# A change to a kernel

A Trainium2 kernel in raw Bass. Each change is traced through the code before it is run; then its result is given, and at the end why.

## The inputs

The reference program's inputs, by name, type and shape:

~~~text
L0_attn_hidden_states: float32 [2, 512, 512]
L0_attn_qkv_w: float32 [512, 1536]
L0_attn_qkv_b: float32 [1536]
L0_attn_out_w: float32 [512, 512]
L0_attn_out_b: float32 [512]
L0_ffn_W_gate: float32 [1376, 512]
L0_ffn_W_up: float32 [1376, 512]
L0_ffn_W_down: float32 [512, 1376]
L1_attn_Win: float32 [64, 512]
L1_attn_bin: float32 [64]
L1_attn_ln1_w: float32 [4, 64]
L1_attn_ln1_b: float32 [4, 64]
L1_attn_phz_re: float32 [4, 64]
L1_attn_phz_im: float32 [4, 64]
L1_attn_lc_re: float32 [4, 64]
L1_attn_lc_im: float32 [4, 64]
L1_attn_sc_lin: float32 [4, 64]
L1_attn_ln2_w: float32 [4, 64]
L1_attn_ln2_b: float32 [4, 64]
L1_attn_W1: float32 [4, 256, 64]
L1_attn_b1: float32 [4, 256]
L1_attn_W2: float32 [4, 64, 256]
L1_attn_b2: float32 [4, 64]
L1_attn_lnl_w: float32 [64]
L1_attn_lnl_b: float32 [64]
L1_attn_Wout: float32 [512, 64]
L1_attn_bout: float32 [512]
L1_ffn_w_gate: float32 [8, 170, 64]
L1_ffn_w_up: float32 [8, 170, 64]
L1_ffn_w_down: float32 [8, 64, 170]
~~~

## The kernel

This version passes the check below. Parts that the changes do not touch are left out, as marked.

~~~python
import numpy as np
import concourse.bass as bass
from concourse import mybir
f32 = mybir.dt.float32
f32r = mybir.dt.float32r
bf16 = mybir.dt.bfloat16
ALU = mybir.AluOpType
ACT = mybir.ActivationFunctionType
AX = mybir.AxisListType
P = 128
B, S, E, H = 2, 512, 512, 32
D = E // H
NT = S // P
KC = E // P
FC = 11
GROUPS = 8
PAIRS = 16
# ... lines 18 to 32 left out
S_BANKS = [[(0, 3, 0)], [(0, 2, 0), (0, 0, 384)], [(0, 1, 0), (1, 1, 256)], [(1, 3, 0)], [(1, 2, 0), (1, 0, 384)]]
T_BANKS = [[(0, 0, 0), (0, 0, 1), (0, 0, 2), (0, 0, 3)], [(0, 1, 1), (0, 1, 2), (0, 1, 3), (0, 3, 3)],
# ... lines 35 to 42 stand in the diff
    if kt == 2:
        return 2 * 512 + 256 * hh
    return (3 * hh + (kt > 0)) * 512 + (384 if kt == 3 else 0)
def triple_slot(k):
    return k * 5 * PAIRS // TRIPLES
# ... lines 48 to 51 left out
def down_in(s):
    f = s - (5 * PAIRS + 1)
    return f if 0 <= f < FC else None
def score_in(s):
    return (s // 5, s % 5) if s < 5 * PAIRS else None
def turn_in(s):
    j = s // 5 - 1
    return (j, s % 5) if 0 <= j < PAIRS else None
def stack_in(s):
    j, i = s // 5, s % 5
    return (j // 2 + 1, i) if j % 2 == 1 and i < 4 and j // 2 + 1 < GROUPS else None
def pv_in(s):
    j, i = s // 5, s % 5
# ... lines 65 to 75 stand in the diff
        if ctx_in(s) is not None:
            at["ctx", ctx_in(s)] = len(at)
        if stack_in(s):
# ... lines 79 to 86 stand in the diff
assert TURNS % 2 == 0
U_QKV, U_FFN, U_DOWN, U_OUT = 0, 12, 12 + 2 * FC, 12 + 3 * FC
UNITS = U_OUT + KC
RAW, SPLIT = 4, 5
W_GATE, W_UP, W_DOWN = range(3)
FLAT = OCT * H8 * C1 // P
HCOLS = FC * P
# ... lines 94 to 126 left out
    return seq
# ... lines 128 to 138 stand in the diff
        if offset is None:
            offset = at[0]
            at[0] += (size + 31) // 32 * 32
        return nc.alloc_sbuf_tensor_at(name, shape, dt, offset=BASE + offset)
# ... lines 143 to 151 left out
    out_bias = sb("out_bias", [P, E], f32)
# ... lines 153 to 164 left out
    X = sb("X", [P, NT, E], f32)
# ... lines 166 to 172 left out
    CN = sb("CN", [P, NT, E], f32)
    o_stack = at[0]
# ... lines 175 to 178 left out
    o_pt = at[0]
# ... lines 180 to 189 left out
    sS = sb("sS", [P, 512], f32)
# ... lines 191 to 194 left out
    rstd = sb("rstd", [P, NT], f32)
# ... lines 196 to 203 stand in the diff
    hsh = [sb(f"hsh{n}", [P, S], f32r, offset=o_stack + 4096 * n) for n in range(2)]
    hsl = [sb(f"hsl{n}", [P, S], f32r, offset=o_stack + 4096 * n + 2048) for n in range(2)]
    CTh = sb("CTh", [P, KC, S], f32r, offset=o_p)
    CTl = sb("CTl", [P, KC, S], f32r, offset=o_p + 8192)
# ... lines 208 to 213 left out
    TU = sb("TU", [P, KC, HCOLS], f32r, offset=o_qk + 22528)
    TD = sb("TD", [P, FC, E], f32r, offset=o_h)
    H1 = sb("H1", [P, FC, S], f32, offset=o_pt)
    w1T = sb("w1T", [P, DEPTH, F1], f32, offset=o_pt + 22528)
    w2T = sb("w2T", [P, DEPTH, 2, C1], f32, offset=o_pt + 22528 + 4096)
# ... lines 219 to 224 left out
    woT = sb("woT", [P, E], f32, offset=o_bias)
    bout = sb("bout", [P, E], f32, offset=o_bias + 2048)
    sel = sb("sel", [8, NT, P], f32, offset=o_bias + 4096)
# ... lines 228 to 230 left out
    xn_last = sb("xn_last", [P, NT, E], f32, offset=o_work)
# ... lines 232 to 238 left out
    winH = sb("winH", [P, KC, 192], f32r, offset=o_h + 3072)
# ... lines 240 to 246 stand in the diff
    tr = [bank(f"tr{n}") for n in range(2)]
# ... lines 248 to 254 stand in the diff
    t1, ab1 = st_, wk12b
# ... lines 256 to 261 left out
    x2_stored = sem("x2_stored")
    raw_in = [sem(f"raw_in{n}") for n in range(RAW)]
    hi_done = sem("hi_done")
    unit_ready = sem("unit_ready")
# ... lines 266 to 272 left out
    turned = sem("turned")
    tr_free = [sem(f"tr_free{n}") for n in range(2)]
# ... lines 275 to 292 left out
    ct_hi = sem("ct_hi")
    o_ready = sem("o_ready")
    s_out = sem("s_out")
    dtanh = sem("dtanh")
    comb = sem("comb")
# ... lines 298 to 307 left out
    small1_in = sem("small1_in")
    x20_in = sem("x20_in")
    xb_in = sem("xb_in")
    arranged = sem("arranged")
    out_used = sem("out_used")
# ... lines 313 to 316 left out
    tu_in = sem("tu_in")
# ... lines 318 to 355 left out
    s1_free = sem("s1_free")
# ... lines 357 to 363 stand in the diff
    def block_of(w, i, k, rows, width):
        return (0 if SIGN[i, k] > 0 else P * FLAT) + (i ^ k) * rows * width
    def arrangement():
        out = []
        for w in (W_GATE, W_UP, W_DOWN):
            rows, width = (C1, H8) if w != W_DOWN else (H8, C1)
            pitch = OCT * width if w == W_DOWN else HCOLS
            for i in range(OCT):
                for k in range(0, OCT, 2):
                    o0, o1 = (block_of(w, i, k + x, rows, width) for x in range(2))
                    src = bass.AP(tensor=tern_d[w].tensor, offset=o0, ap=[[width, rows], [o1 - o0, 2], [1, width]])
                    dst = bass.AP(tensor=arr_d[w].tensor, offset=i * rows * pitch + k * width,
# ... lines 376 to 388 left out
    def unit_free(n):
# ... lines 390 to 392 left out
        if u < U_DOWN:
            return f_ready, FU * b + 12 + u - U_FFN + 1
        if u < U_OUT:
            return down_used, FC * b + u - U_DOWN + 1
        return out_used, KC * b + u - U_OUT + 1
    def hi_by_act(n):
# ... lines 399 to 408 stand in the diff
        @block.sync
        def _(sp):
            for dst, src in ((ident[:, :], A["ident"]), (rope[:, :, :, :], A["rope"]),
                             (tb[:, 0:2 * P], A["mask"])):
                sp.dma_start(dst, src).then_inc(const_in, 16)
            sp.dma_start(qkv_bias[:, :], qkvb_d.partition_broadcast(P)).then_inc(const_in, 16)
            sp.dma_start(out_bias[:, :], outb_d.partition_broadcast(P)).then_inc(const_in, 16)
            copies = list(ARRANGE)
            sp.dma_start(X[:, :, :], x_d[0].rearrange("t p e -> p t e")).then_inc(x_in, 16)
            for b in range(B):
                for u in range(UNITS):
                    n = b * UNITS + u
                    if n >= RAW:
                        sp.wait_ge(unit_ready, n - RAW + 1)
                    sp.dma_start(raw[n % RAW][:, :], w_d[u]).then_inc(raw_in[n % RAW], 16)
                    if b == 0 and u == RAW - 1:
                        for w in range(3):
                            sp.dma_start(wc[w][:, :], A["tern_w"][w]).then_inc(wc_in, 16)
                        for dst, src in ((centre_m[:, :], A["centre"]), (seq_mean[:, :], A["seq_mean"]), (vec[:, :], A["vec"]),
                                         (b1v[:, :], A["b1v"])):
                            sp.dma_start(dst, src).then_inc(small_in, 16)
                    if b == 0 and U_FFN + 4 <= u < U_DOWN:
                        if u == U_FFN + 4:
                            sp.wait_ge(tern_stored, 96)
                        for _ in range(6):
                            if copies:
                                sp.dma_start(*copies.pop(0)).then_inc(arranged, 16)
                    if b == 1 and u == 8:
                        sp.wait_ge(comb, 3 * NT)
                        sp.dma_start(x2_d[0].rearrange("t p e -> p t e"), X[:, :, :]).then_inc(x2_stored, 16)
                    if b == 1 and u == U_FFN:
                        sp.wait_ge(x2_stored, 16)
# ... lines 441 to 451 stand in the diff
                b, i = divmod(t, NT)
                sp.wait_ge(fin, 3 * (t + 1))
                sp.dma_start(out[b, i], X2[b][:, i, :]).then_inc(out_stored, 16)
            sp.wait_ge(out_stored, 16 * B * NT)
        @block.gpsimd
        def _(pool):
            nc.gpsimd.memset(half[:, :], -0.5).then_inc(ones_set, 1)
            nc.gpsimd.memset(V[:, :, :], 1.0).then_inc(ones_set, 1)
            def split(n):
                if not hi_by_act(n):
                    pool.wait_ge(raw_in[n % RAW], 16 * (n // RAW + 1))
                    if n >= SPLIT:
                        pool.wait_ge(*unit_free(n - SPLIT))
                    nc.gpsimd.tensor_scalar(Wh[n % SPLIT][:, :], raw[n % RAW][:, :], 1.0, 0.0, ALU.mult, ALU.add).then_inc(hi_done, 1)
                pool.wait_ge(hi_done, n + 1)
                nc.gpsimd.tensor_tensor(Wl[n % SPLIT][:, :], raw[n % RAW][:, :], F32(Wh[n % SPLIT][:, :]),
                                        ALU.subtract).then_inc(unit_ready, 1)
# ... lines 469 to 478 left out
            def stack(b, g):
                for t in range(2):
# ... lines 481 to 487 stand in the diff
                    nc.gpsimd.tensor_scalar(hi, src, 1.0, 0.0, ALU.mult, ALU.add).then_inc(ts_hi, 1)
                    pool.wait_ge(ts_hi, n + 1)
                    nc.gpsimd.tensor_tensor(lo, src, F32(hi), ALU.subtract).then_inc(ts_ready, 1)
            def polar():
                mult, add, sub = ALU.mult, ALU.add, ALU.subtract
# ... lines 493 to 517 left out
            def norm_rstd(k):
                pool.wait_ge(mv_ready, NT * (k + 1))
                nc.gpsimd.tensor_scalar(vep[:, :], mv[:, :, 1], EPS, 1.0, ALU.add, ALU.mult).then_inc(eps_added, 1)
                pool.wait_ge(eps_added, k + 1)
                nc.gpsimd.tensor_tensor(rstd[:, :], vep[:, :], half[:, 0:NT], ALU.pow).then_inc(rstd_ready, 1)
            pool.wait_ge(ones_set, 2)
            norm_rstd(0)
            for b in range(B):
                u0 = UNITS * b
# ... lines 527 to 534 left out
                stack(b, 0)
                done = 13
                for j in range(PAIRS):
                    if j % 2 == 0 and j // 2 + 1 < GROUPS:
                        stack(b, j // 2 + 1)
                    upto = min(U_DOWN, U_FFN + (2 * FC * (j + 2) + PAIRS - 1) // PAIRS)
                    for n in range(done, upto):
# ... lines 542 to 554 stand in the diff
                    pool.wait_ge(h_ready1, 1 + 2 * (l - 2) + 1)
                nc.gpsimd.tensor_scalar(TAB[l % 2][:, :, 0], ph[:, 4:6, l], 1.0, 0.0, mult, add).then_inc(tab_step, 1)
            def table_double(l, e):
# ... lines 558 to 561 left out
                nc.gpsimd.tensor_scalar(tabB[:, :, 0:m], T[:, :, 0:m], T[:, 1, m - 1:m], 1.0, mult, mult).then_inc(tab_step, 1)
# ... lines 563 to 569 stand in the diff
            pool.wait_ge(wout_in, 16)
            nc.gpsimd.tensor_scalar(winH[:, :, :], winR[:, :, :], 1.0, 0.0, mult, add).then_inc(win_hi, 1)
# ... lines 572 to 576 left out
            for n_step, step in enumerate(STEPS1):
# ... lines 578 to 591 left out
                elif step[0] == "var":
# ... lines 593 to 595 left out
                elif step[0] == "centre" and step[1] % 2 == 1 and step[1] // 2 + 2 < DEPTH:
                    l = step[1] // 2 + 2
                    todo += [(l, -1)] + [(l, e) for e in range(9)]
# ... lines 599 to 605 stand in the diff
                    m = nc.tensor.transpose(tr[n % 2][:, c * P:(c + 1) * P], src, ident[:, :])
                m.then_inc(turned, 1)
            def passes(acc, lh, ll, rh, rl, first, last):
                nc.tensor.matmul(acc, lh, rh, start=first, stop=False)
                nc.tensor.matmul(acc, ll, rh, start=False, stop=False)
                return nc.tensor.matmul(acc, lh, rl, start=False, stop=last)
            def unit(b, u):
                n = UNITS * b + u
                return Wh[n % SPLIT], Wl[n % SPLIT]
            def stack_turn(b, g, i):
                t, p = divmod(i, 2)
                pe.wait_ge(ts_ready, 2 * (GROUPS * b + g) + t + 1)
# ... lines 618 to 626 left out
            nc.tensor.matmul(cx[:, 0:3], V[:, 0, 0:P], asum[:, :], start=True, stop=True).then_inc(tot_ready, 1)
            def norm_turn(k):
                pe.wait_ge(xn_ready, NT * (k + 1))
                for kc in range(KC):
                    n = norm_use(k, kc)
                    if n >= 2:
                        pe.wait_ge(tr_free[n % 2], n // 2)
                    for t in range(NT):
                        m = nc.tensor.transpose(tr[n % 2][:, t * P:(t + 1) * P], NORM[k][1][:, t, kc * P:(kc + 1) * P], ident[:, :])
                    m.then_inc(turned, 1)
            norm_turn(0)
            for b in range(B):
                f0 = FU * b
                for t in range(3):
                    for i in range(NT):
                        n = 4 * t + i
                        if n >= 2:
                            pe.wait_ge(f_free, f0 + n - 1)
# ... lines 645 to 661 stand in the diff
                    if score_in(s):
                        j, i = score_in(s)
# ... lines 664 to 671 stand in the diff
                        if n >= 3:
# ... lines 673 to 677 left out
                    if ctx_in(s) is not None:
                        g = ctx_in(s)
                        pe.wait_ge(cu_ready, GROUPS * b + g + 1)
                        turn(b, ("ctx", g), [CU[:, t * P:(t + 1) * P] for t in range(NT)])
                    for triple in triples_in(s):
                        w, kc = divmod(triple, KC)
                        if kc == 0:
                            pe.wait_ge(unit_ready, UNITS * b + U_FFN + w + 1)
                            pe.wait_ge(f_free, f0 + 12 + w - 1)
                        wh, wl = unit(b, U_FFN + w)
                        c = slice(kc * P, (kc + 1) * P)
                        m = passes(fb[w % 2][:, :], wh[:, c], wl[:, c], XNh[:, kc, :], XNl[:, kc, :], kc == 0, kc == KC - 1)
                        if kc == KC - 1:
                            m.then_inc(f_ready, 1)
                    if score_in(s) and s % 5 == 2:
                        pe.wait_ge(s_half, PAIRS * b + j + 1)
# ... lines 694 to 699 stand in the diff
                        pe.wait_ge(unit_ready, UNITS * b + U_DOWN + f + 1)
                        if f == 0:
                            pe.wait_ge(s_free, 5 * PAIRS * (b + 1))
                            pe.wait_ge(f_free, f0 + FU)
                        wh, wl = unit(b, U_DOWN + f)
                        for t in range(NT):
# ... lines 706 to 711 stand in the diff
                        turn(b, ("p", j, i), [PR[j % 2][:, hh, p_off(qt) + kt * P:p_off(qt) + kt * P + P] for hh, kt, qt in T_BANKS[i]])
                    if pv_in(s) and pv_in(s)[1] < NT:
                        g, kt = pv_in(s)
                        gp = PAIRS * b + 2 * g
                        if kt == 0:
                            for x in range(5):
                                pe.wait_ge(*copied(b, ("p", 2 * g + 1, x)))
                            pe.wait_ge(f_free, f0 + 12)
                            if GROUPS * b + g:
                                pe.wait_ge(cu_ready, GROUPS * b + g)
                        for h in range(4):
                            c = t_col(h % 2, kt)
                            m = nc.tensor.matmul(cx[32 * h:32 * h + 32, kt * P:S], V[:, kt, (4 * g + h) * 32:(4 * g + h + 1) * 32],
                                                 PT[(gp + h // 2) % 3][:, c:c + S - kt * P], start=kt == 0, stop=kt == NT - 1,
# ... lines 726 to 756 stand in the diff
                    if u >= 2:
                        pe.wait_ge(g1_free, u - 1)
# ... lines 759 to 765 stand in the diff
                        for x in range(2):
                            last = norm_use(B + b, 2 + x)
                            pe.wait_ge(tr_free[last % 2], last // 2 + 1)
                T, (xh, xl) = (TG, TU)[mm], XN1[b]
                for kc in range(2 * halfway, 2 * halfway + 2):
                    lhs = T[:, kc, f * P:(f + 1) * P]
                    nc.tensor.matmul(fb[mm][:, :], lhs, xh[:, kc, :], start=kc == 0, stop=False)
# ... lines 773 to 787 left out
            for step in STEPS1:
                kind = step[0]
                if kind == "item":
                    it = step[2]
                    if it[0] == "hid":
                        hidden_item(step[1], *it[1:])
# ... lines 794 to 799 stand in the diff
                    pe.wait_ge(comb, 3 * NT * B)
                    for x in range(2):
                        last = norm_use(3, 2 + x)
                        pe.wait_ge(tr_free[last % 2], last // 2 + 1)
                    for b in range(B):
                        cols = slice(64 * (1 - b), 64 * (1 - b) + P)
# ... lines 806 to 820 left out
                elif kind == "rsT":
                    q = step[1]
                    pe.wait_ge(rs_ready, q + 1)
                    nc.tensor.transpose(tr[1][0:8, P:2 * P], rs1[:, :], ident[:, :]).then_inc(rst_ready, 1)
                elif kind == "spread":
                    q = step[1]
                    pe.wait_ge(rt_ready, q + 1)
                    if q == 0:
                        pe.wait_ge(small1_in, 80)
# ... lines 830 to 855 left out
            for t in range(B * NT):
# ... lines 857 to 859 left out
                rows = slice(64 * b, 64 * b + 64)
                nc.tensor.matmul(sc[t % 2][:, :], y2[rows, i * P:(i + 1) * P], woT[rows, :], start=True, stop=True).then_inc(s1_free, 1)
        @block.scalar
        def _(act):
            def copy_out(n, dst):
                act.wait_ge(turned, n + 1)
# ... lines 866 to 872 stand in the diff
                    act.dma_start(F32(T[:, kc, :]), arr_d[w][kc * P:(kc + 1) * P, :]).then_inc(done, 16)
# ... lines 874 to 876 left out
            def norm_hi(k):
                for kc in range(KC):
                    copy_out(norm_use(k, kc), NORM[k][2][0][:, kc, :]).then_inc(xh_ready, 1)
            def split_hi(n):
                act.wait_ge(raw_in[n % RAW], 16 * (n // RAW + 1))
                if n >= SPLIT:
                    act.wait_ge(*unit_free(n - SPLIT))
                act.wait_ge(hi_done, n)
                nc.scalar.activation(Wh[n % SPLIT][:, :], raw[n % RAW][:, :], ACT.Copy).then_inc(hi_done, 1)
            norm_hi(0)
            split_hi(0)
            for b in range(B):
# ... lines 889 to 892 left out
                if b == 0:
                    act.wait_ge(tern_ready, 6)
                    for w in range(3):
                        for x, src in enumerate((wp[w], wm[w])):
                            act.dma_start(tern_d[w][x].rearrange("(p n) -> p n", p=P), F32(src[:, :])).then_inc(tern_stored, 16)
                    act.wait_ge(tern_stored, 96)
                for s in range(SLOTS):
                    if score_in(s):
# ... lines 901 to 907 stand in the diff
                            e = nc.scalar.activation(PR[j % 2][:, hh, p_off(qt):p_off(qt) + w], sc[n % 3][:, c:c + w], ACT.Exp,
                                                     bias=nm[:, j % 2, S_COL[i] + x:S_COL[i] + x + 1], scale=-1.0)
                        e.then_inc(s_free, 1)
                    for w in ffn_units_after(s):
                        if w % 2 == 0:
# ... lines 913 to 917 left out
                                act.wait_ge(mask_ready, 2)
# ... lines 919 to 926 stand in the diff
                        nc.scalar.activation(hsh[f % 2][:, :], HT[:, f, :], ACT.Copy).then_inc(hs_hi, 1)
                    for u in range(U_DOWN, UNITS):
                        if s == DOWN_HI[u - U_DOWN]:
                            split_hi(UNITS * b + u)
                    if turn_in(s) and turn_in(s)[1] in T_BY_ACT:
                        j, i = turn_in(s)
# ... lines 933 to 966 stand in the diff
                    if x == 0:
                        act.wait_ge(*hidden(b, 2 * FC - 2))
# ... lines 969 to 983 stand in the diff
                    _, n, it = step
                    if it[0] == "hid" and it[3] == 0 and it[4] == 1:
# ... lines 986 to 991 left out
                        nc.scalar.activation(t1[:, :], fb[0][:, :], ACT.Tanh, scale=scales[:, 0:1]).then_inc(t1_ready, 1)
# ... lines 993 to 1009 left out
                elif kind == "turn":
                    act.wait_ge(out_used, KC * B)
# ... lines 1012 to 1017 left out
                elif kind == "rsT":
                    q = step[1]
                    act.wait_ge(rst_ready, q + 1)
                    nc.scalar.activation(rT[:, :], tr[1][0:8, P:2 * P], ACT.Copy).then_inc(rt_ready, 1)
# ... lines 1022 to 1040 left out
        def _(dve):
            def minus_hi(n, dst, hi):
# ... lines 1043 to 1049 stand in the diff
            nc.vector.tensor_copy(maskL[:, :], tb[:, 0:P]).then_inc(mask_ready, 1)
            nc.vector.tensor_copy(maskR[:, :], tb[:, P:2 * P]).then_inc(mask_ready, 1)
            def norm_stats(k):
                if k in (1, 2):
                    dve.wait_ge(xb_in, 16 * k)
                elif k == 0:
                    dve.wait_ge(x_in, 16)
                if k:
                    dve.wait_ge(xn_ready, NT * k)
                for t in range(NT):
                    nc.vector.bn_stats(stat[:, t, :], NORM[k][0][:, t, :]).then_inc(stats, 1)
                for t in range(NT):
                    dve.wait_ge(stats, NT * k + t + 1)
                    nc.vector.bn_aggr(mv[:, t, :], stat[:, t, :]).then_inc(mv_ready, 1)
            def norm_rows(k):
                dve.wait_ge(mv_ready, NT * (k + 1))
                dve.wait_ge(rstd_ready, k + 1)
                for t in range(NT):
                    nc.vector.tensor_scalar(NORM[k][1][:, t, :], NORM[k][0][:, t, :], mv[:, t, 0:1], rstd[:, t:t + 1],
                                            ALU.subtract, ALU.mult).then_inc(xn_ready, 1)
            def norm_lo(k):
                for kc in range(KC):
                    dve.wait_ge(xh_ready, KC * k + kc + 1)
                    minus_hi(norm_use(k, kc), NORM[k][2][1][:, kc, :], NORM[k][2][0][:, kc, :])
# ... lines 1074 to 1076 left out
            for b in range(B):
                if b == 0:
                    dve.wait_ge(tot_ready, 1)
                    mean = 1.0 / (OCT * H8 * C1)
                    nc.vector.tensor_scalar(theta[:, 0, :], cx[:, 0:3], mean, 0.5, ALU.mult, ALU.mult).then_inc(theta_ready, 1)
                    nc.vector.tensor_scalar(theta[:, 1, :], cx[:, 0:3], mean, -0.5, ALU.mult, ALU.mult).then_inc(theta_ready, 1)
# ... lines 1083 to 1087 left out
                for t in range(3):
                    for i in range(NT):
# ... lines 1090 to 1099 left out
                        if t == 2:
                            if b == 0 and i == 0:
                                dve.wait_ge(ones_set, 2)
                            nc.vector.tensor_tensor(V[:, i, :].rearrange("p (h c) -> p h c", c=32)[:, :, 0:D],
                                                    acc.rearrange("p (h d) -> p h d", d=D), bias.rearrange("p (h d) -> p h d", d=D),
                                                    ALU.add).then_inc(f_free, 1)
# ... lines 1106 to 1108 left out
                        nc.vector.tensor_tensor(rx[r % 2][:, :], acc, bias, ALU.add).then_inc(f_free, 1)
# ... lines 1110 to 1119 left out
                        nc.vector.tensor_tensor(QK[t][:, :, i, :], r1[r % 2][:, :].rearrange("p (g c) -> p g c", c=64),
                                                r2[:, :].rearrange("p (g c) -> p g c", c=64), ALU.add).then_inc(qk_ready, 1)
                for i in (1, 3):
                    stack_out(b, 0, i)
                for s in range(SLOTS):
                    if score_in(s):
# ... lines 1126 to 1129 left out
                        if i == 2:
                            m = nc.vector.tensor_reduce(nm[:, j % 2, col:col + 2], sc[n % 3][:, :].rearrange("p (a c) -> p a c", a=2),
                                                        AX.X, ALU.min)
                        else:
                            for x, (hh, qt, c) in enumerate(S_BANKS[i]):
                                m = nc.vector.tensor_reduce(nm[:, j % 2, col + x:col + x + 1], sc[n % 3][:, c:c + P * (qt + 1)],
                                                            AX.X, ALU.min)
# ... lines 1137 to 1143 stand in the diff
                            dve.wait_ge(*copied(b, ("ctx", g - 1)))
                        nc.vector.reciprocal(rinv[:, :], c3[:, :, D]).then_inc(rinv_ready, 1)
                        dve.wait_ge(rinv_ready, GROUPS * b + g + 1)
                        nc.vector.tensor_tensor(CN[:, :, g * 64:(g + 1) * 64].rearrange("p t (h d) -> p t h d", d=D),
                                                c3[:, :, 0:D].rearrange("p (t h) d -> p t h d", t=NT),
                                                rinv[:, :].rearrange("p (t h) -> p t h", t=NT).unsqueeze(3).broadcast_to([P, NT, 4, D]),
                                                ALU.mult).then_inc(tr_free[n % 2], 1)
                    for w in ffn_units_after(s):
                        n = FC * b + w // 2
                        dve.wait_ge(f_ready, FU * b + 12 + w + 1)
                        if w % 2 == 0:
# ... lines 1155 to 1157 left out
                            nc.vector.scalar_tensor_tensor(out=ab[:, :], in0=tb[:, :], scalar=1.0, in1=fb[0][:, :],
                                                           op0=ALU.add, op1=ALU.mult).then_inc(f_free, 1)
                        else:
                            dve.wait_ge(*hidden(b, w - 1))
                            nc.vector.tensor_tensor(HT[:, w // 2, :], ab[:, :], fb[1][:, :], ALU.mult)\
# ... lines 1163 to 1170 stand in the diff
                        j, i = turn_in(s)
                        gp = PAIRS * b + j
                        if i == 1 and gp == 0:
# ... lines 1174 to 1197 stand in the diff
                    dve.wait_ge(comb, 3 * n + 1)
                    dve.wait_ge(s_out, n + 1)
                    nc.vector.tensor_tensor(ab[:, :], ab[:, :], sS[:, :], ALU.mult).then_inc(comb, 1)
# ... lines 1201 to 1210 stand in the diff
                ins.then_inc(conv_step, 1)
                dve.wait_ge(conv_step, steps[0])
            dve.wait_ge(comb, 3 * NT * B)
# ... lines 1214 to 1219 left out
            def normed(q):
                dve.wait_ge(rb_ready, q + 1)
                dve.wait_ge(ds_ready, q + 1)
                nc.vector.tensor_tensor(y_[:, :], dS[:, :], tr[0][:, :], ALU.mult).then_inc(y_ready, 1)
                dve.wait_ge(y_ready, q + 1)
            for step in STEPS1:
                kind = step[0]
                if kind == "item":
                    _, n, it = step
                    if it[0] == "hid" and it[4] == 1:
# ... lines 1230 to 1232 left out
                        if mm == 0:
# ... lines 1234 to 1236 left out
                            nc.vector.scalar_tensor_tensor(out=ab1[:, :], in0=t1[:, :], scalar=1.0, in1=fb[0][:, :],
                                                           op0=ALU.add, op1=ALU.mult).then_inc(g1_free, 1)
                        else:
# ... lines 1240 to 1242 left out
                            nc.vector.tensor_tensor(H1[:, f, :], ab1[:, :], fb[1][:, :], ALU.mult).then_inc(g1_free, 1)
                    if it[0] == "down" and it[3] == FC - 1:
                        _, b, pr, f = it
                        for t in range(2):
# ... lines 1247 to 1250 left out
                            nc.vector.scalar_tensor_tensor(out=Ds[b][:, 2 * pr + t, :], in0=t1[:, :], scalar=1.0, in1=dn1[t][:, :],
                                                           op0=ALU.add, op1=ALU.mult).then_inc(ds1_ready, 1)
# ... lines 1253 to 1359 left out
        for kc in range(KC):
# ... lines 1361 to 1392 left out
def kernel(**inputs):
# ... lines 1394 to 1397 left out
    A = {name: nc.dram_tensor(name, a.shape, mybir.dt.from_np(a.dtype), kind="ExternalInput").ap() for name, a in arrays.items()}
# ... lines 1399 to 1402 left out
~~~

## The check

Each version is built for the chip and then run in the instruction-level simulator with its race detector on. The run must end, and the outputs must be finite and agree with the reference within bounds. A version can fail by a data race, a semaphore race, a deadlock, NaN or inf, wrong values, a read of memory that it has not written, or a refusal by the build. The simulator fills memory that was never written with NaN and refuses most reads of bytes that still belong to an earlier tile.

## Change 1, to the kernel above

~~~diff
--- before.py
+++ after.py
@@ -35,8 +35,10 @@
            [(0, 2, 2), (0, 2, 3), (1, 2, 2), (1, 2, 3)],
            [(1, 0, 0), (1, 0, 1), (1, 0, 2), (1, 0, 3)], [(1, 1, 1), (1, 1, 2), (1, 1, 3), (1, 3, 3)]]
 T_BY_ACT = (0, 2, 3)
-SLOTS = 5 * (PAIRS + 3)
+SLOTS = 5 * PAIRS + FC + 1
 TRIPLES = 2 * FC * KC
+LAST_DOWN = 5 * PAIRS + FC
+NORM_STATS, NORM_ROWS, NORM_TURN = 5 * PAIRS + 4, 5 * PAIRS + 6, 5 * PAIRS + 8
 def p_off(qt):
     return P * qt * (qt + 1) // 2
 def t_col(hh, kt):
@@ -65,11 +67,10 @@
     return ((j - 3) // 2, i) if j % 2 == 1 and 3 <= j <= 2 * GROUPS + 1 else None
 def ctx_in(s):
     j, i = s // 5, s % 5
-    return (j - 4) // 2 if j % 2 == 0 and j >= 4 and i == 0 and (j - 4) // 2 < GROUPS else None
+    g = (j - 4) // 2
+    return g if j % 2 == 0 and j >= 4 and i == (1 if g < GROUPS - 1 else 0) and g < GROUPS else None
 def turn_order():
     at = {}
-    for kc in range(KC):
-        at["xn", kc] = len(at)
     for i in range(4):
         at["stack", 0, i] = len(at)
     for s in range(SLOTS):
@@ -79,8 +80,12 @@
             at["stack", *stack_in(s)] = len(at)
         if turn_in(s):
             at["p", *turn_in(s)] = len(at)
-    for kc in range(KC):
-        at["ctxf", kc] = len(at)
+        if s == NORM_TURN:
+            for kc in range(KC):
+                at["xn", kc] = len(at)
+        if s == LAST_DOWN:
+            for kc in range(KC):
+                at["ctxf", kc] = len(at)
     return at
 TURN = turn_order()
 TURNS = len(TURN)
@@ -128,11 +133,11 @@
 def seq_count(seq, name, q):
     return sum(1 for x in seq if x[0] == name and x[1] == q)
 STEPS1 = steps1()
-DOWN_HI = [5 * PAIRS - 4 + n for n in range(FC + KC)]
+DOWN_HI = [min(5 * PAIRS - 3 + n, LAST_DOWN) for n in range(FC + KC)]
 AHEAD, HS = 2, 4
 def down_number(b, pr, f):
     return FC * (2 * b + pr) + f
-def program(nc, A, out, stop_after_block0=False):
+def program(nc, A, out):
     at = [0]
     def sb(name, shape, dt, offset=None):
         size = int(np.prod(shape[1:])) * (2 if dt == bf16 else 4)
@@ -196,8 +201,8 @@
     rinv = sb("rinv", [P, 16], f32)
     assert BASE + at[0] <= nc.sbuf_usable_end, at[0]
     xn_first = sb("xn_first", [P, NT, E], f32, offset=o_h)
-    xn_later = sb("xn_later", [P, NT, E], f32, offset=o_pt)
-    XB = sb("XB", [P, NT, E], f32, offset=o_pt + 8192)
+    xn_later = [sb(f"xn_later{b}", [P, NT, E], f32, offset=o_pt + 10240 * ((PAIRS * (b + 1) - 3) % 3)) for b in range(B)]
+    XB = sb("XB", [P, NT, E], f32, offset=o_stack + 8192)
     rx = [sb(f"rx{n}", [P, E], f32, offset=o_h + 8192 + 2048 * n) for n in range(2)]
     r1 = [sb(f"r1{n}", [P, E], f32, offset=o_h + 12288 + 2048 * n) for n in range(2)]
     r2 = sb("r2", [P, E], f32, offset=o_h + 16384)
@@ -240,7 +245,7 @@
     winL = sb("winL", [P, KC, 192], f32r, offset=o_h + 6144)
     XN1 = [(XNh, XNl), (XMh, XMl)]
     X2 = [X20, X]
-    NORM = [(X, xn_first, XN1[0]), (XB, xn_later, XN1[0]), (XB, xn_later, XN1[0]), (X, xn_last, XN1[1])]
+    NORM = [(X, xn_first, XN1[0]), (XB, xn_later[0], XN1[0]), (XB, xn_later[1], XN1[0]), (X, xn_last, XN1[1])]
     def bank(name):
         return nc.alloc_psum_tensor(name, [P, 512], f32)
     sc = [bank(f"sc{n}") for n in range(3)]
@@ -248,7 +253,7 @@
     cx = bank("cx")
     fb = [bank(f"fb{n}") for n in range(2)]
     dn = [sc[0], sc[1], sc[2], fb[0]]
-    ob = [fb[1], cx]
+    ob = [fb[1], cx, tr[0], tr[1]]
     OUT_TILES = (3, 0, 1, 2)
     dn1 = [sc[2], cx]
     MT, MZ = [tz, z_], [y_, dS]
@@ -357,7 +362,7 @@
     fin = sem("fin")
     scale_ready = sem("scale_ready")
     x_d, w_d, qkvb_d, outb_d = A["x"], A["w0"], A["qkv_b"], A["out_b"]
-    x2_d = out if stop_after_block0 else nc.dram_tensor("x2_scratch", (B, NT, P, E), f32, kind="Internal").ap()
+    x2_d = nc.dram_tensor("x2_scratch", (B, NT, P, E), f32, kind="Internal").ap()
     tern_d = [nc.dram_tensor(f"tern{w}", (2, P * FLAT), f32, kind="Internal").ap() for w in range(3)]
     arr_d = [nc.dram_tensor(f"arranged{w}", shape, f32, kind="Internal").ap() for w, shape in
              enumerate(((E, HCOLS), (E, HCOLS), (HCOLS, E)))]
@@ -399,10 +404,12 @@
         u = n % UNITS
         return u < U_FFN or u >= U_DOWN
     def copied(b, key):
-        n = TURNS * b + TURN[key]
+        n = use(b, key)
         return tr_free[n % 2], n // 2 + 1
     def norm_use(k, kc):
-        return TURNS * k + TURN["xn", kc] if k <= B else TURNS * B + KC + kc
+        return kc if k == 0 else use(k - 1, ("xn", kc)) if k <= B else KC + TURNS * B + kc
+    def use(b, key):
+        return KC + TURNS * b + TURN[key]
     def hidden(b, w):
         return f_free, FU * b + 12 + w + 1
     with nc.Block() as block:
@@ -441,11 +448,6 @@
                         sp.dma_start(X[:, :, :], x_d[1].rearrange("t p e -> p t e")).then_inc(x_in, 16)
             assert not copies
             sp.wait_ge(arranged, 16 * len(ARRANGE))
-            if stop_after_block0:
-                sp.wait_ge(comb, 3 * NT * B)
-                sp.dma_start(x2_d[1].rearrange("t p e -> p t e"), X[:, :, :]).then_inc(x2_stored, 16)
-                sp.wait_ge(x2_stored, 16 * B)
-                return
             sp.wait_ge(proj_ready, 1)
             sp.dma_start(F32(TD[:, :, :]), arr_d[W_DOWN].rearrange("(c p) e -> p c e", p=P)).then_inc(td_in, 16)
             for t in range(B * NT):
@@ -481,7 +483,7 @@
                     n = 2 * (GROUPS * b + g) + t
                     if n >= 2:
                         b0, g0 = divmod(GROUPS * b + g - 1, GROUPS)
-                        pool.wait_ge(turned, TURNS * b0 + TURN["stack", g0, 2 * t + 1] + 1)
+                        pool.wait_ge(turned, use(b0, ("stack", g0, 2 * t + 1)) + 1)
                     src = QK[t][:, g, :, :].rearrange("p t (h d) -> p (t h) d", d=D).unsqueeze(2).broadcast_to([P, 16, 2, D])
                     dst = TS[t][:, :, :].rearrange("p n (a c d) -> p n a c d", a=2, c=2)
                     hi, lo = (dst[:, :, :, 0, :], dst[:, :, :, 1, :]) if t == 0 else (dst[:, :, 0, :, :], dst[:, :, 1, :, :])
@@ -542,13 +544,11 @@
                         split(u0 + n)
                     done = max(done, upto)
                 for n in range(done, UNITS):
+                    if n == U_DOWN + 8:
+                        norm_rstd(b + 1)
                     split(u0 + n)
                 if b == 0:
                     polar()
-                if not (stop_after_block0 and b):
-                    norm_rstd(b + 1)
-            if stop_after_block0:
-                return
             mult, add, sub = ALU.mult, ALU.add, ALU.subtract
             def table_start(l):
                 if l >= 2:
@@ -563,7 +563,7 @@
                 pool.wait_ge(tab_step, base + 2)
                 nc.gpsimd.tensor_tensor(T[:, 0, m:2 * m], tabA[:, 0, 0:m], tabB[:, 1, 0:m], sub).then_inc(tab_step, 1)
                 nc.gpsimd.tensor_tensor(T[:, 1, m:2 * m], tabB[:, 0, 0:m], tabA[:, 1, 0:m], add).then_inc(tab_step, 1)
-            pool.wait_ge(turned, TURNS * (B - 1) + TURN["p", PAIRS - 1, 4] + 1)
+            pool.wait_ge(turned, use(B - 1, ("p", PAIRS - 1, 4)) + 1)
             table_start(0)
             for e in range(9):
                 table_double(0, e)
@@ -599,7 +599,7 @@
         @block.tensor
         def _(pe):
             def turn(b, key, blocks):
-                n = TURNS * b + TURN[key]
+                n = use(b, key)
                 if n >= 2:
                     pe.wait_ge(tr_free[n % 2], n // 2)
                 for c, src in enumerate(blocks):
@@ -645,17 +645,20 @@
                         elif b and n == 0:
                             pe.wait_ge(comb, 3 * NT * (b - 1) + 1)
                         elif b:
-                            pe.wait_ge(s_out, NT * b - 1)
+                            pe.wait_ge(s_out, NT * (b - 1) + 1)
                         for kc in range(KC):
                             if i == 0:
                                 pe.wait_ge(unit_ready, UNITS * b + U_QKV + 4 * t + kc + 1)
                             if n == 0:
-                                pe.wait_ge(*copied(b, ("xn", kc)))
+                                n0 = norm_use(b, kc)
+                                pe.wait_ge(tr_free[n0 % 2], n0 // 2 + 1)
                             wh, wl = unit(b, U_QKV + 4 * t + kc)
                             c = slice(i * P, (i + 1) * P)
                             m = passes(fb[n % 2][:, :], XNh[:, kc, c], XNl[:, kc, c], wh[:, :], wl[:, :], kc == 0, kc == KC - 1)
                             if kc == KC - 1:
                                 m.then_inc(f_ready, 1)
+                if b:
+                    pe.wait_ge(comb, 3 * NT * b)
                 for i in range(4):
                     stack_turn(b, 0, i)
                 for s in range(SLOTS):
@@ -664,8 +667,6 @@
                         g, n = j // 2, 5 * PAIRS * b + s
                         if n == 0:
                             pe.wait_ge(mask_ready, 2)
-                        elif s == 0:
-                            pe.wait_ge(comb, 3 * NT * b)
                         if i == 0:
                             for x in range(4):
                                 pe.wait_ge(*copied(b, ("stack", g, x)))
@@ -694,6 +695,9 @@
                         score(sc[n % 3], q, k, j, *S_BANKS[2][1]).then_inc(s_ready, 1)
                     if stack_in(s):
                         stack_turn(b, *stack_in(s))
+                    if s == LAST_DOWN:
+                        for kc in range(2):
+                            turn(b, ("ctxf", kc), [CN[:, t, kc * P:(kc + 1) * P] for t in range(NT)])
                     if down_in(s) is not None:
                         f = down_in(s)
                         pe.wait_ge(hs_ready, FC * b + f + 1)
@@ -706,6 +710,9 @@
                             c = slice(t * P, (t + 1) * P)
                             m = passes(dn[t][:, :], hsh[f % 2][:, c], hsl[f % 2][:, c], wh[:, :], wl[:, :], f == 0, f == FC - 1)
                         m.then_inc(down_used, 1)
+                    if s == LAST_DOWN:
+                        for kc in range(2, KC):
+                            turn(b, ("ctxf", kc), [CN[:, t, kc * P:(kc + 1) * P] for t in range(NT)])
                     if turn_in(s):
                         j, i = turn_in(s)
                         pe.wait_ge(s_free, 5 * PAIRS * b + 5 * j + (3 if i < 2 else 5))
@@ -726,31 +733,22 @@
                                                  skip_group_check=True)
                         if kt == NT - 1:
                             m.then_inc(pv_done, 1)
+                    if s == NORM_TURN:
+                        norm_turn(b + 1)
                 for kc in range(KC):
-                    pe.wait_ge(*copied(b, ("ctx", GROUPS - 1)))
-                    turn(b, ("ctxf", kc), [CN[:, t, kc * P:(kc + 1) * P] for t in range(NT)])
-                for first in (0, 2):
-                    if first:
-                        if not (stop_after_block0 and b):
-                            norm_turn(b + 1)
-                        pe.wait_ge(s_out, NT * b + 2)
-                    for kc in range(KC):
-                        if not first:
-                            pe.wait_ge(*copied(b, ("ctxf", kc)))
-                            pe.wait_ge(unit_ready, UNITS * b + U_OUT + kc + 1)
-                        wh, wl = unit(b, U_OUT + kc)
-                        for x in range(2):
-                            i = OUT_TILES[first + x]
-                            c = slice(i * P, (i + 1) * P)
-                            m = passes(ob[x][:, :], CTh[:, kc, c], CTl[:, kc, c], wh[:, :], wl[:, :], kc == 0, kc == KC - 1)
-                            if kc == KC - 1 and x == 0:
-                                m.then_inc(o_ready, 1)
-                        if first:
+                    pe.wait_ge(*copied(b, ("ctxf", kc)))
+                    pe.wait_ge(unit_ready, UNITS * b + U_OUT + kc + 1)
+                    wh, wl = unit(b, U_OUT + kc)
+                    for x, i in enumerate(OUT_TILES):
+                        if kc == 0 and x == 2:
+                            pe.wait_ge(*copied(b, ("ctxf", KC - 2)))
+                            pe.wait_ge(*copied(b, ("ctxf", KC - 1)))
+                        c = slice(i * P, (i + 1) * P)
+                        m = passes(ob[x][:, :], CTh[:, kc, c], CTl[:, kc, c], wh[:, :], wl[:, :], kc == 0, kc == KC - 1)
+                        if x == NT - 1:
                             m.then_inc(out_used, 1)
                         elif kc == KC - 1:
                             m.then_inc(o_ready, 1)
-            if stop_after_block0:
-                return
             def hidden_item(n, b, f, mm, halfway):
                 u = 2 * (FC * b + f) + mm
                 if halfway == 0:
@@ -759,7 +757,7 @@
                     elif mm == 0:
                         pe.wait_ge(comb, 3 * NT * (B - 1) + 1)
                     else:
-                        pe.wait_ge(s_out, NT * B - 1)
+                        pe.wait_ge(s_out, NT * (B - 1) + 1)
                     if b == 0 and f == 0:
                         pe.wait_ge((tg_in, tu_in)[mm], 16 * KC)
                     if f == 0 and mm == 0:
@@ -794,6 +792,7 @@
                     else:
                         down_item(*it[1:])
                 elif kind == "turn":
+                    pe.wait_ge(comb, 3 * NT * B)
                     norm_turn(3)
                 elif kind == "proj":
                     pe.wait_ge(win_ready, 1)
@@ -866,7 +865,7 @@
                 return nc.scalar.activation(dst, tr[n % 2][:, :], ACT.Copy)
             def stack_out(b, g, i):
                 t, p = divmod(i, 2)
-                n = TURNS * b + TURN["stack", g, i]
+                n = use(b, ("stack", g, i))
                 copy_out(n, (QS, KS)[t][g % 2][:, p, :]).then_inc(tr_free[n % 2], 1)
             def load_rows(w, T, done, chunks):
                 for kc in chunks:
@@ -901,7 +900,7 @@
                         j, i = score_in(s)
                         n = 5 * PAIRS * b + s
                         if i == 0 and j >= 2:
-                            act.wait_ge(turned, TURNS * b + TURN["p", j - 2, 4] + 1)
+                            act.wait_ge(turned, use(b, ("p", j - 2, 4)) + 1)
                         act.wait_ge(m_ready, n + 1)
                         for x, (hh, qt, c) in enumerate(S_BANKS[i]):
                             w = P * (qt + 1)
@@ -919,8 +918,8 @@
                             nc.scalar.activation(tb[:, :], fb[0][:, :], ACT.Tanh, scale=0.5).then_inc(tanh_ready, 1)
                     if stack_in(s) and stack_in(s)[1] % 2 == 0:
                         stack_out(b, *stack_in(s))
-                    if down_in(s) is not None:
-                        f = down_in(s)
+                    if down_in(s + 1) is not None:
+                        f = down_in(s + 1)
                         act.wait_ge(*hidden(b, 2 * f + 1))
                         if f >= 2:
                             act.wait_ge(down_used, FC * b + f - 1)
@@ -933,34 +932,39 @@
                         gp = PAIRS * b + j
                         if i == 0 and gp >= 3:
                             act.wait_ge(pv_done, (gp - 3) // 2 + 1)
-                        n = TURNS * b + TURN["p", j, i]
+                        n = use(b, ("p", j, i))
                         copy_out(n, PT[gp % 3][:, 512 * i:512 * i + 512]).then_inc(tr_free[n % 2], 1)
                     if pv_in(s) and pv_in(s)[1] == NT:
                         g = pv_in(s)[0]
                         act.wait_ge(pv_done, GROUPS * b + g + 1)
                         if g:
-                            act.wait_ge(turned, TURNS * b + TURN["ctx", g - 1] + 1)
+                            act.wait_ge(turned, use(b, ("ctx", g - 1)) + 1)
                         nc.scalar.activation(CU[:, :], cx[:, :], ACT.Copy).then_inc(cu_ready, 1)
-                        if g == GROUPS - 1 and not (stop_after_block0 and b):
-                            if b:
-                                act.wait_ge(x2_stored, 16)
-                            act.dma_start(XB[:, :, :], (x2_d[0] if b else x_d[1]).rearrange("t p e -> p t e")).then_inc(xb_in, 16)
-                            if b:
-                                load_rows(W_UP, TU, tu_in, range(KC - 1))
-                                for dst, src in ((w1T[:, :, :], A["w1T"]), (w2T[:, :, :, :], A["w2T"]), (woT[:, :], A["woT"]),
-                                                 (sel[:, :, :], A["sel"]), (bout[:, :], A["bout"].partition_broadcast(P))):
-                                    act.dma_start(dst, src).then_inc(small1_in, 16)
-                    if b == B - 1 and s == 5 * PAIRS and not stop_after_block0:
+                    if s == 5 * PAIRS:
+                        if b:
+                            act.wait_ge(x2_stored, 16)
+                        act.dma_start(XB[:, :, :], (x2_d[0] if b else x_d[1]).rearrange("t p e -> p t e")).then_inc(xb_in, 16)
+                    if s == NORM_TURN:
+                        norm_hi(b + 1)
+                    if b == B - 1 and s == LAST_DOWN - 1:
+                        load_rows(W_UP, TU, tu_in, range(KC - 1))
+                        for dst, src in ((w1T[:, :, :], A["w1T"]), (w2T[:, :, :, :], A["w2T"]), (woT[:, :], A["woT"]),
+                                         (sel[:, :, :], A["sel"]), (bout[:, :], A["bout"].partition_broadcast(P))):
+                            act.dma_start(dst, src).then_inc(small1_in, 16)
+                    if s == LAST_DOWN:
+                        for kc in range(KC):
+                            copy_out(use(b, ("ctxf", kc)), CTh[:, kc, :]).then_inc(ct_hi, 1)
+                    if b == B - 1 and s == 5 * PAIRS:
                         act.wait_ge(*copied(b, ("stack", GROUPS - 1, 3)))
                         act.wait_ge(arranged, 16 * len(ARRANGE))
                         load_rows(W_GATE, TG, tg_in, range(KC))
-                for kc in range(KC):
-                    copy_out(TURNS * b + TURN["ctxf", kc], CTh[:, kc, :]).then_inc(ct_hi, 1)
-                if b == B - 1 and not stop_after_block0:
-                    act.wait_ge(turned, TURNS * b + TURN["ctxf", KC - 1] + 1)
+                if b == B - 1:
+                    act.wait_ge(turned, use(b, ("ctxf", KC - 1)) + 1)
                     load_rows(W_UP, TU, tu_in, [KC - 1])
+                if b < B - 1:
+                    split_hi(UNITS * (b + 1))
                 act.wait_ge(down_used, FC * (b + 1))
-                if b == B - 1 and not stop_after_block0:
+                if b == B - 1:
                     act.dma_start(winR[:, :, :], A["win"]).then_inc(wout_in, 16)
                     act.dma_start(X20[:, :, :], x2_d[0].rearrange("t p e -> p t e")).then_inc(x20_in, 16)
                 for x, i in enumerate(OUT_TILES):
@@ -969,15 +973,9 @@
                     else:
                         act.wait_ge(comb, 3 * (NT * b + x - 1) + 1)
                     nc.scalar.activation(tb[:, :], dn[i][:, :], ACT.Tanh, scale=0.25).then_inc(dtanh, 1)
-                    if x == 1 and not (stop_after_block0 and b):
-                        norm_hi(b + 1)
-                        if b < B - 1:
-                            split_hi(UNITS * (b + 1))
                 if b == 0:
                     act.wait_ge(polar_ready, 1)
                     nc.scalar.activation(decay[:, :], ph[:, 7, :], ACT.Tanh).then_inc(decay_ready, 1)
-            if stop_after_block0:
-                return
             for step in STEPS1:
                 kind = step[0]
                 if kind == "item":
@@ -1043,7 +1041,7 @@
                 nc.vector.tensor_tensor(dst, tr[n % 2][:, :], F32(hi), ALU.subtract).then_inc(tr_free[n % 2], 1)
             def stack_out(b, g, i):
                 t, p = divmod(i, 2)
-                n = TURNS * b + TURN["stack", g, i]
+                n = use(b, ("stack", g, i))
                 dve.wait_ge(turned, n + 1)
                 nc.vector.tensor_copy((QS, KS)[t][g % 2][:, p, :], tr[n % 2][:, :]).then_inc(tr_free[n % 2], 1)
             dve.wait_ge(const_in, 80)
@@ -1137,7 +1135,7 @@
                         m.then_inc(m_ready, 1)
                     if ctx_in(s) is not None:
                         g = ctx_in(s)
-                        n = TURNS * b + TURN["ctx", g]
+                        n = use(b, ("ctx", g))
                         dve.wait_ge(turned, n + 1)
                         c3 = tr[n % 2][:, :].rearrange("p (n c) -> p n c", c=32)
                         if g:
@@ -1163,8 +1161,8 @@
                                 .then_inc(f_free, 1)
                     if stack_in(s) and stack_in(s)[1] % 2 == 1:
                         stack_out(b, *stack_in(s))
-                    if down_in(s) is not None:
-                        f = down_in(s)
+                    if down_in(s + 1) is not None:
+                        f = down_in(s + 1)
                         dve.wait_ge(hs_hi, FC * b + f + 1)
                         nc.vector.tensor_tensor(hsl[f % 2][:, :], HT[:, f, :], F32(hsh[f % 2][:, :]), ALU.subtract).then_inc(hs_ready, 1)
                     if turn_in(s) and turn_in(s)[1] not in T_BY_ACT:
@@ -1174,24 +1172,27 @@
                             dve.wait_ge(tern_stored, 96)
                         if i == 1 and gp >= 3:
                             dve.wait_ge(pv_done, (gp - 3) // 2 + 1)
-                        n = TURNS * b + TURN["p", j, i]
+                        n = use(b, ("p", j, i))
                         dve.wait_ge(turned, n + 1)
                         nc.vector.tensor_copy(PT[gp % 3][:, 512 * i:512 * i + 512], tr[n % 2][:, :])\
                             .then_inc(tr_free[n % 2], 1)
-                more = not (stop_after_block0 and b)
-                for kc in range(KC):
-                    dve.wait_ge(ct_hi, KC * b + kc + 1)
-                    minus_hi(TURNS * b + TURN["ctxf", kc], CTl[:, kc, :], CTh[:, kc, :])
-                if more:
-                    norm_stats(b + 1)
-                    norm_rows(b + 1)
+                    if s == NORM_STATS:
+                        norm_stats(b + 1)
+                    if s == NORM_ROWS:
+                        norm_rows(b + 1)
+                    if s == NORM_TURN:
+                        norm_lo(b + 1)
+                    if s == LAST_DOWN:
+                        for kc in range(KC):
+                            dve.wait_ge(ct_hi, KC * b + kc + 1)
+                            minus_hi(use(b, ("ctxf", kc)), CTl[:, kc, :], CTh[:, kc, :])
                 dve.wait_ge(x_in, 16 * (b + 1))
                 for x, i in enumerate(OUT_TILES):
                     n = NT * b + x
-                    dve.wait_ge(*((o_ready, 3 * b + x + 1) if x < 3 else (out_used, KC * (b + 1))))
+                    dve.wait_ge(*((o_ready, (NT - 1) * b + x + 1) if x < NT - 1 else (out_used, KC * (b + 1))))
                     if n:
                         dve.wait_ge(comb, 3 * n)
-                    nc.vector.tensor_tensor(sS[:, :], ob[x % 2][:, :], out_bias[:, :], ALU.add).then_inc(s_out, 1)
+                    nc.vector.tensor_tensor(sS[:, :], ob[x][:, :], out_bias[:, :], ALU.add).then_inc(s_out, 1)
                     dve.wait_ge(dtanh, n + 1)
                     nc.vector.scalar_tensor_tensor(out=ab[:, :], in0=tb[:, :], scalar=1.0, in1=dn[i][:, :],
                                                    op0=ALU.add, op1=ALU.mult).then_inc(comb, 1)
@@ -1201,10 +1202,6 @@
                     dve.wait_ge(comb, 3 * n + 2)
                     nc.vector.scalar_tensor_tensor(out=X[:, i, :], in0=ab[:, :], scalar=0.25, in1=X[:, i, :],
                                                    op0=ALU.mult, op1=ALU.add).then_inc(comb, 1)
-                    if x == 1 and more:
-                        norm_lo(b + 1)
-            if stop_after_block0:
-                return
             steps = [0]
             def step_done(ins):
                 steps[0] += 1
~~~

### Trace

1. The hunks, in order.
 - `SLOTS` goes from 95 to 92; `LAST_DOWN` = 91; `NORM_STATS, NORM_ROWS, NORM_TURN` = 84, 86, 88.
 - `ctx_in` moves to i = 1 for g < 7. `turn_order` drops the leading "xn" and adds "xn" at slot 88 and "ctxf" at 91.
 - `DOWN_HI` becomes min(77 + n, 91). The stop flag goes everywhere.
 - `xn_later` becomes two tensors over `PT`; `XB` moves to `o_stack + 8192`.
 - `ob` gains `tr[0]`, `tr[1]`; `x2_d` is always Internal.
 - `use` replaces the turn arithmetic, offset by KC.
 - Pool runs `norm_rstd(b + 1)` before unit 42 of a block.
 - PE: new s_out and comb waits, ctxf turns at slot 91, `norm_turn` at 88, one output pass over four banks.
 - ACT and DVE: `down_in(s + 1)`, norm and ctxf work moved into slots, XB and TU loads moved.

2. Turn numbering. Do PE and `turn_order` agree? The entries are 4 + 28 stacks, 80 "p", 8 ctx, 4 xn, 4 ctxf = 128, which is even. Before slot 88 there are 32 + 80 + 7 = 119, so xn is 119..122, ctx 7 (slot 90) is 123 and ctxf is 124..127. The first norm uses 0..3, so `use(0, key)` starts at 4. Block 1 ends at 4 + 128 + 127 = 259, and norm 3 starts at KC + 256 = 260. PE's order inside a slot is ctx, stack, p, then norm; ctxf stands alone at 91. The numbering agrees.

3. The removed `pe.wait_ge(*copied(b, ("ctx", GROUPS - 1)))`. Does a ctxf turn read CN too early? In block 0, ctx 7 is use 127 on `tr[1]`. ctxf 0 is use 128 and waits only `tr_free[0] >= 64`, which is use 126. It reads columns 0..127, groups 0 and 1, while ctx 7 writes columns 448..511. ctxf 1 is use 129 and waits `tr_free[1] >= 64`, which is use 127 itself, so ctxf 3 follows the write. The bytes are disjoint, and the early groups were ordered by earlier `tr_free` waits.

4. `XB` at `o_stack + 8192`. Who holds those bytes? Lines 175 to 178 are left out; the stack buffers KS are the likely tenants. ACT issues the load at s = 80 with no new wait in block 0. Its last exp, slot 79, waited `m_ready`, which DVE gives after `s_ready`, so every score matmul has finished reading QS and KS. `hsh` and `hsl` end at `o_stack + 8192`, exactly where XB begins. In block 1 the stack copies rewrite the region after stack turns, which PE issues after `norm_turn(1)` waited `xn_ready`, hence after XB was read.

5. `xn_later`. b = 0: 13 % 3 = 1; b = 1: 29 % 3 = 2. Pair 13 goes with pv group 6, while pv group 7 (slots 85..88) reads pairs 14 and 15, in slots 2 and 0 for b = 0. DVE writes rows at slot 86. Has it seen group 6 finish? At slot 81 (j = 15, i = 1) it waits `pv_done` at (15 - 3)//2 + 1 = 7, or 15 in block 1. That covers groups 0..6. `xn_later[1]` spans `o_pt + 20480` to 28672 and overlaps `w1T` at 22528. ACT loads `w1T` at slot 90, after `norm_hi(2)` at slot 88 waited for all four xn turns. The overlap is ordered.

6. XNh is rewritten at slot 88. The last triple is 87·80//88 = slot 79. PE's xn transposes come after, and the Trainium skill's TensorE page says matmuls start and complete in program order; `turned` therefore implies that the readers are done.

7. Could slots deadlock around `norm_rstd`? Pool reaches n = 42 after split 41. Unit 41's hi half is ACT's at slot 84 and needs down_used 3 (f = 2, PE slot 83). DVE runs stats at 84, after hsl for f = 4, which needs hsh 4 and so down_used 3. XB was issued at 80. DVE at 86 waits rstd, which needs only mv and pool past 41. PE's f = 7 at slot 88 needs unit 41, already split; f = 8 at 89 needs unit 42, split after rstd. ACT at 88 splits unit 45, which needs f = 6 (PE slot 87), then copies xn. DVE at 88 frees `tr`, so xn 2 and 3 proceed.

8. The last slots. ACT 89 copies CU after pv group 7 (slot 88). PE 90 turns ctx 7, then f = 9; DVE 90 does ctx 7, then hsl 10, which needs f = 8 done. PE 91 turns ctxf 0 and 1, runs f = 10, then turns 2 and 3. ACT 91 first splits unit 48, which needs f = 9 (PE slot 90), then copies; DVE frees each. Unit 49's `split_hi` needs f = 10, which does not depend on it. No cycle appears.

9. hsh reuse with `down_in(s + 1)`: f at slot 80 + f waits down_used f - 1, meaning f - 2 is done, the previous user of `hsh[f % 2]`. FFN units end in slot 79, so `hidden(b, 1)` is reachable at 80.

10. Output banks. Before x = 2, PE waits ctxf 2 and 3 copied; their parities are even and odd, so `tr[0]` and `tr[1]` are both drained. `cx` was read by the CU copy, awaited through ctx 7. `fb[1]` is covered by the f_free wait at f = 0. The four interleaved groups lie in four banks, so one start flag does not clear another group's bits, as the Trainium skill's PSUM page describes per bank. o_ready rises 3 per block, and DVE waits 3b + x + 1 for x < 3 and `out_used` for x = 3. The counts match.

11. Reuse afterwards. Block 1's first `fb[1]` needs `s_out >= 1`, and only x = 0 reads `fb[1]`; `fb[0]` waits the first comb. `tr`, `cx` and `sc` are next touched after `comb >= 12` on PE, added ahead of the stack turns; the removed s == 0 wait is subsumed. In the last phase `norm_turn(3)` gains `comb >= 24`. The waits of `down_item` on `cx` are left out; `cx` is now last read at x = 1, earlier than before.

12. TU chunks 0..2 move from slot 89 to 90, after ACT waited for pv group 7; the last chunk waits for ctxf 3 to be turned. The early table work on pool follows split 48, which needs f = 9 at PE slot 90, later than every read of XB and `xn_later[1]`.

13. Weighing. No printed line leaves an unordered access, a miscount or a cycle. The riskiest new access is XB over the stack buffers, closed by ACT's `act.wait_ge(m_ready, n + 1)` at slot 79. Next is ctxf 0 reading CN beside the write of ctx 7, closed by disjoint columns. The residue is the aliasing on left-out allocation lines. The forecast is that the version passes.

Verdict before the run: it passes the check (chance of passing: 79 in 100).

### Result

The version passed the check.

## Why change 1 passed

A near version deadlocked:

~~~text
DeadlockException: Deadlock detected!
simulate(): machine quiescent with 22 timeline(s) still parked — deadlock:
  core 0 I-3125: parked on SemWait { wait: SyncWait { sync_type: semaphore, id: 109, ant_name: Some("unit_ready"), wait_mode: sem_ge_imm, wait_value: Some(35), wait_reg: None }, receive_overhead_ns: 12 }
  core 0 I-378: parked on SemWait { wait: SyncWait { sync_type: semaphore, id: 109, ant_name: Some("unit_ready"), wait_mode: sem_ge_imm, wait_value: Some(35), wait_reg: None }, receive_overhead_ns: 0 }
[cut]
~~~

From that version to this one:

~~~diff
--- before.py
+++ after.py
@@ -546,8 +546,8 @@
                 for n in range(done, UNITS):
                     if n == U_DOWN + 8:
-                            split(u0 + n)
+                        norm_rstd(b + 1)
+                    split(u0 + n)
                 if b == 0:
                     polar()
-                norm_rstd(b + 1)
             mult, add, sub = ALU.mult, ALU.add, ALU.subtract
             def table_start(l):
~~~

The change most easily breaks in Pool's order of `norm_rstd(b + 1)` and the down and output splits. ACT makes the hi half of units 34 to 48. Its `norm_hi(b + 1)` sits at slot 88 and waits for turns that need `rstd`, while `DOWN_HI` puts units 46 to 48 at slots 89 to 91. If Pool computed rstd only after unit 48, ACT would wait on Pool and Pool on ACT (not run). The lines `if n == U_DOWN + 8: norm_rstd(b + 1)`, then `split(u0 + n)` for every n, do rstd after unit 41, so f = 7 and the turns at slot 88 can proceed.

The near version had `split(u0 + n)` inside that `if`, and `norm_rstd(b + 1)` still after the loop, which Pool never reached. `done` ends the pair loop at 34, so units 34 to 41 are skipped. Pool then stops in the split of unit 42, where `pool.wait_ge(hi_done, n + 1)` asks for 43: ACT cannot make the hi half of unit 38, because SP holds that unit's load until `unit_ready` is 35. So `unit_ready` stops at 34. The message has two timelines parked on `unit_ready` at 35. PE asks that value at f = 0, `UNITS * b + U_DOWN + f + 1`; SP asks it at n = 38, `n - RAW + 1`. Those two are the likely waiters, as the message names no engine. The rule comes from the code: a semaphore wait is met only if every counted increment is issued.

On a chip. No chip run of this version is shown, and a pass in the simulator leaves that open.

The trace in hindsight. Step 7 decided the case. Its numbers recount: unit 41's hi at slot 84 needs `down_used` 3; f = 7 falls in slot 88 and f = 8 in slot 89; unit 45 is split at slot 88 after f = 6. It did not say why rstd cannot follow the loop. Step 4 rested on left-out lines for the owners of `o_stack + 8192` and for DVE's `s_ready` wait, and step 11 left `down_item`'s waits open; the pass settles these doubts for the simulator only.

To carry over. When per-unit work on one engine is reordered around a norm step, count that every unit still gets its increment, and check that the step precedes any split whose other half comes after the norm's consumer on the other engine.
